# A change to a kernel

A Trainium2 kernel in Tile for eight cores. Each change is traced through the code before it is run; then its result is given, and at the end why.

## The inputs

From the reference program:

~~~python
kernel_name = 'mk_adaln_d1_jaxref_r4_48d38d'
~~~

The reference program's inputs, by name, type and shape, before any split over the cores:

~~~text
L0_attn_x: bfloat16 [4, 1024, 256]
L0_attn_w_qkv: bfloat16 [768, 256]
L0_attn_b_qkv: bfloat16 [768]
L0_attn_w_o: bfloat16 [256, 256]
L0_attn_b_o: bfloat16 [256]
L0_ffn_gate_weight: bfloat16 [32, 256]
L0_ffn_e_score_correction_bias: bfloat16 [32]
L0_ffn_experts_gate_up: bfloat16 [32, 256, 256]
L0_ffn_experts_down: bfloat16 [32, 256, 128]
L0_ffn_shared_gate_w: bfloat16 [256, 256]
L0_ffn_shared_up_w: bfloat16 [256, 256]
L0_ffn_shared_down_w: bfloat16 [256, 256]
L0_c: bfloat16 [4, 256]
L0_wmod: bfloat16 [256, 1536]
~~~

## The kernel

This version passes the check below.

~~~python
import concourse.tile as tile
from concourse import mybir, bass
AF = mybir.ActivationFunctionType
ALU = mybir.AluOpType
AX = mybir.AxisListType
BF = mybir.dt.bfloat16
F16 = mybir.dt.float16
F32 = mybir.dt.float32
F32R = mybir.dt.float32r
B8 = ("core_a", "core_b", "hbm")
def input_shard_spec():
    return {
        "L0_attn_x": (("core_a", "core_b"), None, None),
        "L0_attn_w_qkv": ("hbm", None),
        "L0_attn_b_qkv": ("hbm",),
        "L0_c": (("core_a", "core_b"), None),
    }
def kernel(tc, ins, outs):
    nc = tc.nc
    x_d = ins["L0_attn_x"]
    with (
        tc.sbuf_pool(name="cst", bufs=1) as cst,
        tc.sbuf_pool(name="wrk", bufs=2) as wrk,
        tc.psum_pool(name="psS", bufs=2) as psS,
        tc.psum_pool(name="psG", bufs=3) as psG,
        tc.psum_pool(name="psO", bufs=1) as psO,
        tc.tile_pool(name="drm", bufs=2, space=bass.MemoryType.DRAM) as drm,
    ):
        x_sb = cst.tile([128, 8, 256], BF, name="x_sb")
        xv = x_d[0].rearrange("(t p) d -> p t d", p=128)
        nc.scalar.dma_start(out=x_sb[:, 0:4, :], in_=xv[:, 0:4, :])
        nc.sync.dma_start(out=x_sb[:, 4:8, :], in_=xv[:, 4:8, :])
        c_col = cst.tile([128, 2], BF, name="c_col")
        nc.scalar.dma_start(out=c_col[:], in_=ins["L0_c"][0].rearrange("(k p) -> p k", p=128))
        wmod = cst.tile([128, 2, 1536], BF, name="wmod")
        wmv = ins["L0_wmod"][:].rearrange("(k p) n -> p k n", p=128)
        nc.sync.dma_start(out=wmod[:, :, 0:512], in_=wmv[:, :, 0:512])
        wqT = cst.tile([128, 2, 384], BF, name="wqT")
        nc.sync.dma_start_transpose(wqT[:], ins["L0_attn_w_qkv"][:])
        b_row = cst.tile([1, 384], BF, name="b_row")
        nc.gpsimd.dma_start(out=b_row[:], in_=ins["L0_attn_b_qkv"][:].rearrange("(o n) -> o n", o=1))
        nc.sync.dma_start(out=wmod[:, :, 512:1536], in_=wmv[:, :, 512:1536])
        bo_b = cst.tile([128, 256], BF, name="bo_b")
        nc.gpsimd.dma_start(out=bo_b[:], in_=ins["L0_attn_b_o"][:].rearrange("(o n) -> o n", o=1).broadcast_to([128, 256]))
        eb_b = cst.tile([128, 32], BF, name="eb_b")
        nc.gpsimd.dma_start(out=eb_b[:], in_=ins["L0_ffn_e_score_correction_bias"][:].rearrange("(o n) -> o n", o=1).broadcast_to([128, 32]))
        xo = cst.tile([128, 4, 256], BF, name="xo")
        pid = nc.gpsimd.partition_id()
        nc.gpsimd.dma_start(out=xo[:], in_=x_d[0, bass.ds((pid % 2) * 512, 512), :].rearrange("(k p) d -> p k d", p=128))
        woT = cst.tile([128, 2, 256], BF, name="woT")
        nc.sync.dma_start_transpose(woT[:], ins["L0_attn_w_o"][:])
        gtT = cst.tile([128, 2, 32], BF, name="gtT")
        nc.sync.dma_start_transpose(gtT[:], ins["L0_ffn_gate_weight"][:])
        guT = cst.tile([128, 2, 34 * 256], BF, name="guT")
        dnT = cst.tile([128, 34 * 256], BF, name="dnT")
        guf = ins["L0_ffn_experts_gate_up"][:].rearrange("e i h -> (e i) h")
        dnf = ins["L0_ffn_experts_down"][:].rearrange("e o i -> (e o) i")
        for e in range(2):
            nc.sync.dma_start_transpose(guT[:, :, (32 + e) * 256:(32 + e) * 256 + 128], ins["L0_ffn_shared_gate_w"][e * 128:(e + 1) * 128, :])
            nc.sync.dma_start_transpose(guT[:, :, (32 + e) * 256 + 128:(33 + e) * 256], ins["L0_ffn_shared_up_w"][e * 128:(e + 1) * 128, :])
        nc.sync.dma_start_transpose(dnT[:, 32 * 256:34 * 256].rearrange("p (a f) -> p a f", a=2), ins["L0_ffn_shared_down_w"][:])
        for q in range(4):
            nc.sync.dma_start_transpose(guT[:, :, q * 2048:(q + 1) * 2048], guf[q * 2048:(q + 1) * 2048, :])
            nc.sync.dma_start_transpose(dnT[:, q * 2048:(q + 1) * 2048].rearrange("p (a f) -> p a f", a=1), dnf[q * 2048:(q + 1) * 2048, :])
        nc.scalar.preload_act_table_set("natural_log_exp_and_others")
        idf = cst.tile([128, 128], F32, name="idf")
        nc.vector.memset(idf[:], 0.0)
        nc.gpsimd.affine_select(out=idf[:], in_=idf[:], pattern=[[-1, 128]], compare_op=ALU.not_equal, fill=1.0, base=0, channel_multiplier=1)
        wq = cst.tile([128, 2, 8, 32], F32R, name="wq")
        wk = cst.tile([128, 2, 8, 32], F32R, name="wk")
        wv = cst.tile([128, 2, 8, 16], F32R, name="wv")
        nc.gpsimd.memset(wk[:].bitcast(F32), 0.0)
        nc.gpsimd.memset(wq[:].bitcast(F32), 0.0)
        E = cst.tile([128, 128], BF, name="E")
        nc.vector.memset(E[:], 0.0)
        for i in range(4):
            nc.vector.memset(E[32 * i:32 * i + 16, 32 * i + 16:32 * i + 17], 1.0)
        ones = cst.tile([128, 128], BF, name="ones")
        nc.vector.memset(ones[:], 1.0)
        onesf = cst.tile([128, 1], F32, name="onesf")
        nc.vector.memset(onesf[:], 1.0)
        eps = cst.tile([128, 1], F32, name="eps")
        nc.vector.memset(eps[:], 1e-5)
        tiny = cst.tile([128, 1], F32, name="tiny")
        nc.vector.memset(tiny[:], 1e-19)
        mhalf = cst.tile([128, 1], F32, name="mhalf")
        nc.vector.memset(mhalf[:], -0.5)
        OY = psO.tile([128, 512], F32, name="OY")
        nc.vector.memset(OY[:], 0.0)
        Ov = OY[:, 0:136].rearrange("p (h r d) -> p h r d", h=2, r=4)
        Yv = OY[:, 256:512]
        br2 = cst.tile([1, 2, 8, 32], BF, name="br2")
        nc.gpsimd.memset(br2[:], 0.0)
        nc.gpsimd.memset(br2[:, 1, :, 16:17], -1.0)
        V = cst.tile([128, 8, 8, 17], F16, name="V")
        nc.gpsimd.memset(V[:, :, :, 16:17], 1.0)
        idb = cst.tile([128, 128], BF, name="idb")
        nc.gpsimd.tensor_copy(idb[:], idf[:])
        nidx = cst.tile([128, 32], F32, name="nidx")
        nc.gpsimd.iota(nidx[:], pattern=[[-1, 32]], base=0, channel_multiplier=0, allow_small_or_imprecise_dtypes=True)
        nc.gpsimd.tensor_scalar(nidx[:], nidx[:], 1e-30, 0.0, op0=ALU.mult, op1=ALU.add)
        ec = cst.tile([128, 2], F32, name="ec")
        nc.scalar.activation(ec[:], c_col[:], AF.Exp, scale=-1.0)
        nc.vector.tensor_scalar(ec[:], ec[:], 1.0, None, op0=ALU.add)
        nc.vector.reciprocal(ec[:], ec[:])
        nc.vector.tensor_tensor(ec[:], ec[:], c_col[:], op=ALU.mult)
        sc2 = cst.tile([128, 2, 2], BF, name="sc2")
        nc.vector.tensor_copy(sc2[:, :, 0], ec[:])
        nc.vector.tensor_tensor(sc2[:, :, 1], ec[:], sc2[:, :, 0], op=ALU.subtract)
        mcol = cst.tile([128, 8], F32, name="mcol")
        def mod_cols(g):
            pm = psG.tile([128, 512], F32, name="pm", tag="gu")
            for n in range(4):
                blk = 6 * g + n
                for k in range(2):
                    nc.tensor.matmul(pm[:, 2 * n:2 * n + 2], lhsT=wmod[:, k, blk * 128:(blk + 1) * 128], rhs=sc2[:, k, :], start=(k == 0), stop=(k == 1))
            mtmp = wrk.tile([128, 8], F32, name="mtmp")
            nc.vector.tensor_copy(mtmp[:], pm[:, :8])
            mt = mtmp[:].rearrange("p (n t) -> p n t", t=2)
            nc.vector.tensor_tensor(mcol[:, 4 * g:4 * g + 4], mt[:, :, 0], mt[:, :, 1], op=ALU.add)
            nc.vector.tensor_scalar(mcol[:, 4 * g + 2:4 * g + 4], mcol[:, 4 * g + 2:4 * g + 4], 1.0, None, op0=ALU.add)
        mod_cols(0)
        wqv = wqT[:].rearrange("p k (h c) -> p k h c", c=48)
        for k in range(2):
            nc.gpsimd.tensor_copy(wk[:, k, :, 0:16], wqv[:, k, :, 16:32])
        for k in range(2):
            nc.gpsimd.tensor_scalar(wq[:, k, :, 0:16], wqv[:, k, :, 0:16], 0.25, 0.0, op0=ALU.mult, op1=ALU.add)
        for k in range(2):
            nc.gpsimd.tensor_copy(wv[:, k, :, :], wqv[:, k, :, 32:48])
        brv = b_row[:].rearrange("o (h c) -> o h c", c=48)
        nc.gpsimd.tensor_scalar(br2[:, 0, :, 0:16], brv[:, :, 0:16], 0.25, 0.0, op0=ALU.mult, op1=ALU.add)
        nc.gpsimd.tensor_copy(br2[:, 1, :, 0:16], brv[:, :, 16:32])
        bv = cst.tile([1, 128], BF, name="bv")
        nc.gpsimd.tensor_copy(bv[:].rearrange("o (h c) -> o h c", c=16), brv[:, :, 32:48])
        pb = psG.tile([128, 512], F32, name="pb", tag="gu")
        for n in range(4):
            qk, qd = n // 2, n % 2
            nc.tensor.matmul(pb[:, n:n + 1], lhsT=br2[:, qk, qd * 4:qd * 4 + 4, :], rhs=ones[0:1, 0:1], start=True, stop=True)
        nc.tensor.matmul(pb[:, 4:5], lhsT=E[:], rhs=ones[:, 0:1], start=True, stop=True)
        bcol = cst.tile([128, 5], F32, name="bcol")
        nc.vector.tensor_copy(bcol[:], pb[:, :5])
        rmask = cst.tile([128, 1], F32, name="rmask")
        nc.vector.tensor_scalar(rmask[:], bcol[:, 4:5], 1.0 / 16, None, op0=ALU.mult)
        st = cst.tile([128, 8, 6], F32, name="st")
        mv = cst.tile([128, 8, 2], F32, name="mv")
        rstd = cst.tile([128, 8], F32, name="rstd")
        nmr = cst.tile([128, 8], F32, name="nmr")
        z = wrk.tile([128, 8, 256], F32, name="z", tag="big")
        E0 = wrk.tile([128, 4096], F32R, name="E0", tag="ev", bufs=1)
        hT = E0[:, 0:2048].rearrange("p (k n) -> p k n", k=2)
        early = [E0[:, 2048 + 512 * i:2560 + 512 * i].bitcast(F32) for i in range(4)]
        def ln_stats(hf):
            h4 = slice(4 * hf, 4 * hf + 4)
            for t in range(4 * hf, 4 * hf + 4):
                nc.vector.bn_stats(st[:, t, :], x_sb[:, t, :])
            for t in range(4 * hf, 4 * hf + 4):
                nc.vector.bn_aggr(mv[:, t, :], st[:, t, :])
            nc.scalar.activation(rstd[:, h4], mv[:, h4, 1], AF.Ln, bias=eps[:])
            nc.scalar.activation(rstd[:, h4], rstd[:, h4], AF.Exp, scale=-0.5)
            nc.vector.scalar_tensor_tensor(nmr[:, h4], in0=mv[:, h4, 0], scalar=-1.0, in1=rstd[:, h4], op0=ALU.mult, op1=ALU.mult)
        def ln_apply(hf):
            pz = psS.tile([128, 2, 512], F32, name="pz", tag="S")
            for i in range(4):
                t = 4 * hf + i
                if i % 2 == 0:
                    nc.scalar.activation(z[:, t, :], x_sb[:, t, :], AF.Identity, scale=rstd[:, t:t + 1], bias=nmr[:, t:t + 1])
                else:
                    nc.gpsimd.tensor_scalar(z[:, t, :], x_sb[:, t, :], rstd[:, t:t + 1], nmr[:, t:t + 1], op0=ALU.mult, op1=ALU.add)
                for k in range(2):
                    nc.tensor.transpose(pz[:, k, i * 128:(i + 1) * 128], z[:, t, k * 128:(k + 1) * 128], idf[:])
            sl = slice(hf * 512, hf * 512 + 512)
            nc.scalar.activation(hT[:, 0, sl], pz[:, 0, :], AF.Identity, scale=mcol[:, 2:3], bias=mcol[:, 0:1])
            nc.vector.tensor_scalar(hT[:, 1, sl], pz[:, 1, :], mcol[:, 3:4], mcol[:, 1:2], op0=ALU.mult, op1=ALU.add)
        ln_stats(0)
        ln_apply(0)
        ln_stats(1)
        ln_apply(1)
        KT = cst.tile([128, 2, 1024], F32R, name="KT")
        QT = cst.tile([128, 2, 1024], F32R, name="QT")
        hq = hT.rearrange("p k (s b a) -> p k a b s", b=2, a=8)
        def proj_k(qd, kmh, hf):
            sl = slice(hf * 512, hf * 512 + 512)
            pk = psG.tile([128, 512], F32, name="pk", tag="gu")
            for k in range(2):
                nc.tensor.matmul(pk[:], lhsT=wk[:, k, qd * 4:qd * 4 + 4, :], rhs=hT[:, k, sl], start=(k == 0), stop=(k == 1))
            if qd == 0:
                nc.scalar.activation(KT[:, qd, sl], pk[:], AF.Identity, bias=bcol[:, 2 + qd:3 + qd])
            else:
                nc.vector.tensor_scalar(KT[:, qd, sl], pk[:], bcol[:, 2 + qd:3 + qd], None, op0=ALU.add)
            nc.vector.tensor_reduce(kmh[:, 0, hf:hf + 1], KT[:, qd, sl], axis=AX.X, op=ALU.max)
            nc.vector.tensor_reduce(kmh[:, 1, hf:hf + 1], KT[:, qd, sl], axis=AX.X, op=ALU.min)
        def key_range(kmh):
            km = wrk.tile([128, 2], F32, name="km")
            nc.vector.tensor_tensor(km[:, 0:1], kmh[:, 0, 0:1], kmh[:, 0, 1:2], op=ALU.max)
            nc.vector.tensor_tensor(km[:, 1:2], kmh[:, 1, 0:1], kmh[:, 1, 1:2], op=ALU.min)
            nc.vector.tensor_tensor(km[:], km[:], km[:], op=ALU.mult)
            Ek = wrk.tile([128, 2, 128], BF, name="Ek")
            for i in range(2):
                nc.vector.tensor_scalar(Ek[:, i, :], E[:], km[:, i:i + 1], km[:, i:i + 1], op0=ALU.mult, op1=ALU.mult)
            return Ek
        def proj_q(qd, hf):
            pq = psG.tile([128, 512], F32, name="pq", tag="gu")
            for r2 in range(2):
                o = pq[:].rearrange("p (a b s) -> p a b s", a=4, b=2)[:, :, r2, :]
                for k in range(2):
                    nc.tensor.matmul(o, lhsT=wq[:, k, qd * 4:qd * 4 + 4, :], rhs=hq[:, k, hf * 4:hf * 4 + 4, r2, :], start=(k == 0), stop=(k == 1))
            q_sb = early[hf]
            nc.scalar.activation(q_sb, pq[:], AF.Identity, bias=bcol[:, qd:qd + 1])
            q2 = wrk.tile([128, 512], F32, name="q2", bufs=1)
            nc.scalar.activation(q2[:], q_sb, AF.Square)
            q4 = wrk.tile([128, 3, 512], BF, name="q4")
            if qd == 0:
                nc.scalar.activation(q4[:, 2, :], q2[:], AF.Square)
            else:
                nc.gpsimd.tensor_tensor(q4[:, 2, :], q2[:], q2[:], op=ALU.mult)
            nc.vector.scalar_tensor_tensor(q4[:, 0, :], in0=q_sb, scalar=0.0, in1=q4[:, 2, :], op0=ALU.is_gt, op1=ALU.mult)
            nc.gpsimd.tensor_tensor(q4[:, 1, :], q4[:, 2, :], q4[:, 0, :], op=ALU.subtract)
            return q_sb, q4
        def calc_c(qd, hf, q_sb, q4, Ek):
            pc = psG.tile([128, 512], F32, name="pc", tag="gu")
            for i in range(2):
                nc.tensor.matmul(pc[:], lhsT=Ek[:, i, :], rhs=q4[:, i, :], start=(i == 0), stop=(i == 1))
            c1 = early[2 + hf]
            nc.scalar.activation(c1, pc[:], AF.Ln, bias=tiny[:])
            nc.scalar.activation(c1, c1, AF.Exp, scale=0.25)
            nc.vector.scalar_tensor_tensor(QT[:, qd, hf * 512:hf * 512 + 512], in0=c1, scalar=rmask[:], in1=q_sb, op0=ALU.mult, op1=ALU.add)
        def proj_v(g):
            pv = psG.tile([128, 4, 128], F32, name="pv", tag="gu")
            for i in range(4):
                t = 4 * g + i
                for k in range(2):
                    nc.tensor.matmul(pv[:, i, :], lhsT=hT[:, k, t * 128:(t + 1) * 128], rhs=wv[:, k, :, :], start=(k == 0), stop=False)
                nc.tensor.matmul(pv[:, i, :], lhsT=ones[0:1, :], rhs=bv[:], start=False, stop=True)
            for i in range(4):
                nc.vector.tensor_copy(V[:, 4 * g + i, :, 0:16], pv[:, i, :].rearrange("p (h d) -> p h d", d=16))
        kmh0 = cst.tile([128, 2, 2], F32, name="kmh0")
        kmh1 = cst.tile([128, 2, 2], F32, name="kmh1")
        proj_k(0, kmh0, 0)
        proj_k(0, kmh0, 1)
        qh0 = proj_q(0, 0)
        Ek0 = key_range(kmh0)
        calc_c(0, 0, *qh0, Ek0)
        proj_v(0)
        proj_v(1)
        qh1 = proj_q(0, 1)
        calc_c(0, 1, *qh1, Ek0)
        KTs = cst.tile([128, 2, 1024], F32R, name="KTs")
        QTs = cst.tile([128, 2, 1024], F32R, name="QTs")
        def prep():
            mod_cols(1)
            yield
            gtr = cst.tile([128, 2, 32], F32R, name="gtr")
            nc.gpsimd.tensor_copy(gtr[:], gtT[:])
            scb = wrk.tile([128, 2, 2, 128], BF, name="scb", bufs=1)
            for k in range(2):
                for j in range(2):
                    nc.gpsimd.tensor_scalar(scb[:, k, j, :], ones[:], sc2[:, k, j:j + 1], 0.0, op0=ALU.mult, op1=ALU.add)
            yield
            gab = []
            for n, off in ((0, 512), (1, 1280)):
                pg = psG.tile([128, 512], F32, name="pg", tag="gu")
                for k in range(2):
                    for j in range(2):
                        nc.tensor.matmul(pg[:, :256], lhsT=scb[:, k, j, :], rhs=wmod[:, k, off:off + 256], start=(k + j == 0), stop=(k + j == 2))
                yield
                gr = wrk.tile([128, 256], F32, name="gr", bufs=1)
                nc.vector.tensor_copy(gr[:], pg[:, :256])
                sg = wrk.tile([128, 256], F32, name="sg", bufs=1)
                nc.gpsimd.tensor_scalar(sg[:], gr[:], 0.0, 2.0, op0=ALU.is_ge, op1=ALU.mult)
                ab = wrk.tile([128, 256], F32, name="ab", bufs=1)
                nc.gpsimd.tensor_scalar(ab[:], gr[:], -1.0, 0.25, op0=ALU.mult, op1=ALU.max)
                yield
                nc.vector.tensor_tensor(ab[:], ab[:], gr[:], op=ALU.max)
                gt = cst.tile([128, 256], F32, name=f"g{n}")
                nc.vector.scalar_tensor_tensor(gt[:], in0=sg[:], scalar=-1.0, in1=ab[:], op0=ALU.add, op1=ALU.mult)
                gab.append(gt)
                yield
            wo2 = cst.tile([128, 2, 256], F32R, name="wo2")
            for k in range(2):
                nc.gpsimd.tensor_tensor(wo2[:, k, :], woT[:, k, :], gab[0][:], op=ALU.mult)
            gabo = wrk.tile([128, 256], F32, name="gabo", bufs=1)
            nc.gpsimd.tensor_tensor(gabo[:], gab[0][:], bo_b[:], op=ALU.mult)
            for k in range(4):
                nc.gpsimd.tensor_tensor(xb[:, k, :], xo[:, k, :], gabo[:], op=ALU.add)
            sml.update(gtr=gtr, gb=gab[1], wo2=wo2)
        def prep_q1():
            for hf in range(2):
                sl = slice(hf * 512, hf * 512 + 512)
                pk = psG.tile([128, 512], F32, name="pk", tag="gu")
                for k in range(2):
                    nc.tensor.matmul(pk[:], lhsT=wk[:, k, 4:8, :], rhs=hT[:, k, sl], start=(k == 0), stop=(k == 1))
                yield
                nc.vector.tensor_scalar(KT[:, 1, sl], pk[:], bcol[:, 3:4], None, op0=ALU.add)
                yield
                nc.vector.tensor_reduce(kmh1[:, 0, hf:hf + 1], KT[:, 1, sl], axis=AX.X, op=ALU.max)
                nc.vector.tensor_reduce(kmh1[:, 1, hf:hf + 1], KT[:, 1, sl], axis=AX.X, op=ALU.min)
            qs = []
            for hf in range(2):
                pq = psG.tile([128, 512], F32, name="pq", tag="gu")
                for r2 in range(2):
                    o = pq[:].rearrange("p (a b s) -> p a b s", a=4, b=2)[:, :, r2, :]
                    for k in range(2):
                        nc.tensor.matmul(o, lhsT=wq[:, k, 4:8, :], rhs=hq[:, k, hf * 4:hf * 4 + 4, r2, :], start=(k == 0), stop=(k == 1))
                yield
                q_sb = early[hf]
                nc.vector.tensor_scalar(q_sb, pq[:], bcol[:, 1:2], None, op0=ALU.add)
                q2 = wrk.tile([128, 512], F32, name="q2", bufs=1)
                nc.gpsimd.tensor_tensor(q2[:], q_sb, q_sb, op=ALU.mult)
                q4 = wrk.tile([128, 3, 512], BF, name="q4")
                nc.gpsimd.tensor_tensor(q4[:, 2, :], q2[:], q2[:], op=ALU.mult)
                qs.append((q_sb, q4))
                yield
            Ek1 = key_range(kmh1)
            for q_sb, q4 in qs:
                yield
                nc.vector.scalar_tensor_tensor(q4[:, 0, :], in0=q_sb, scalar=0.0, in1=q4[:, 2, :], op0=ALU.is_gt, op1=ALU.mult)
                nc.gpsimd.tensor_tensor(q4[:, 1, :], q4[:, 2, :], q4[:, 0, :], op=ALU.subtract)
            yield
            c1s = []
            for hf, (q_sb, q4) in enumerate(qs):
                yield
                pc = psG.tile([128, 512], F32, name="pc", tag="gu")
                for i in range(2):
                    nc.tensor.matmul(pc[:], lhsT=Ek1[:, i, :], rhs=q4[:, i, :], start=(i == 0), stop=(i == 1))
                c1 = early[2 + hf]
                nc.scalar.activation(c1, pc[:], AF.Ln, bias=tiny[:])
                nc.scalar.activation(c1, c1, AF.Exp, scale=0.25)
                c1s.append(c1)
            for hf, (q_sb, q4) in enumerate(qs):
                yield
                nc.vector.scalar_tensor_tensor(QT[:, 1, hf * 512:hf * 512 + 512], in0=c1s[hf], scalar=rmask[:], in1=q_sb, op0=ALU.mult, op1=ALU.add)
            swap(1)
        def swap(qd):
            for T, Ts in ((KT, KTs), (QT, QTs)):
                for g in range(2):
                    nc.sync.dma_start(out=Ts[64 * g:64 * g + 64, qd, :].bitcast(F32), in_=T[64 - 64 * g:128 - 64 * g, qd, :].bitcast(F32))
        sml = {}
        xb = cst.tile([128, 4, 256], F32, name="xb")
        mine = cst.tile([128, 4, 256], BF, name="mine")
        den = cst.tile([128, 4, 2, 8], F32, name="den")
        x1s = cst.tile([128, 4, 256], F32, name="x1s")
        def out_proj(p, a):
            pa = psG.tile([128, 512], F32, name="pa", tag="gu")
            for h in range(2):
                nc.tensor.transpose(pa[:, h * 128:(h + 1) * 128], a[:, h].rearrange("p r d -> p (r d)"), idf[:])
            aT = wrk.tile([128, 2, 2, 64], F32R, name="aT")
            nc.vector.tensor_copy(aT[:].rearrange("p b h s -> p h b s"), pa[:, :256].rearrange("p (h b s) -> p h b s", h=2, b=2))
            po = psG.tile([128, 512], F32, name="po", tag="gu")
            for r2 in range(2):
                nc.tensor.matmul(po[:, :256], lhsT=aT[:, r2].rearrange("p h s -> p (h s)"), rhs=sml["wo2"][:, r2, :], start=(r2 == 0), stop=(r2 == 1))
            nc.vector.tensor_tensor(x1s[:, p, :], po[:, :256], xb[:, p, :], op=ALU.add)
        def S_emit(u):
            p, hf = u // 8, u // 4 % 2
            qd = p // 2
            S = [psS.tile([128, 1024], F32, name="S", tag="S") for _ in range(2)]
            Ps = []
            sl = slice(hf * 512, hf * 512 + 512)
            for g in range(2):
                t = 2 * (u % 4) + g
                for h in range(2):
                    if p == 0 or g == 0:
                        b, K, Q = 64 * (p % 2) + 32 * h, KT, QT
                    else:
                        b, K, Q = 64 * (1 - p % 2) + 32 * h, KTs, QTs
                    nc.tensor.matmul(S[g][:, h * 512:h * 512 + 512], lhsT=K[b:b + 32, qd, t * 128:(t + 1) * 128], rhs=Q[b:b + 32, qd, sl], start=True, stop=True)
            for g in range(2):
                P = wrk.tile([128, 2, 512], BF, name="P", bufs=4)
                nc.scalar.activation(P[:].rearrange("p a b -> p (a b)"), S[g][:], AF.Exp)
                Ps.append(P)
            return Ps
        def AV_emit(u, Ps):
            p = u // 8
            for g in range(2):
                t = 2 * (u % 4) + g
                for h in range(2):
                    for r in range(4):
                        nc.tensor.matmul(Ov[:, h, r, :], lhsT=Ps[g][:, h, r * 128:(r + 1) * 128], rhs=V[:, t, 2 * p + h, :],
                                         start=False, stop=(t == 7), skip_group_check=True)
        avals = {}
        def half_end(p, hf):
            if hf == 0:
                avals[p] = wrk.tile([128, 2, 8, 16], F32, name="a")
            a = avals[p]
            oc = wrk.tile([128, 2, 4, 17], F32, name="oc")
            nc.vector.tensor_copy(oc[:], Ov)
            nc.vector.memset(OY[:, 0:136], 0.0)
            nc.gpsimd.tensor_copy(den[:, p, hf, :].rearrange("p (h r) -> p h r", h=2), oc[:, :, :, 16])
            rec = wrk.tile([128, 2, 4], F32, name="rec")
            nc.vector.reciprocal(rec[:], oc[:, :, :, 16])
            for h in range(2):
                nc.vector.tensor_tensor(a[:, h, 4 * hf:4 * hf + 4, :], oc[:, h, :, 0:16],
                                        rec[:, h].rearrange("p (r o) -> p r o", o=1).broadcast_to([128, 4, 16]), op=ALU.mult)
        chunk = {}
        def chain(p):
            a = avals[p]
            yield "S"
            pa = psG.tile([128, 512], F32, name="pa", tag="gu")
            for h in range(2):
                nc.tensor.transpose(pa[:, h * 128:(h + 1) * 128], a[:, h].rearrange("p r d -> p (r d)"), idf[:])
            yield "W"
            aT = wrk.tile([128, 2, 2, 64], F32R, name="aT")
            nc.vector.tensor_copy(aT[:].rearrange("p b h s -> p h b s"), pa[:, :256].rearrange("p (h b s) -> p h b s", h=2, b=2))
            yield "S"
            x1 = x1s[:, p, :]
            po = psG.tile([128, 512], F32, name="po", tag="gu")
            for r2 in range(2):
                nc.tensor.matmul(po[:, :256], lhsT=aT[:, r2].rearrange("p h s -> p (h s)"), rhs=sml["wo2"][:, r2, :], start=(r2 == 0), stop=(r2 == 1))
            yield "W"
            nc.vector.tensor_tensor(x1, po[:, :256], xb[:, p, :], op=ALU.add)
            yield
            s6 = wrk.tile([128, 6], F32, name="s6")
            nc.vector.bn_stats(s6[:], x1)
            yield
            m2 = wrk.tile([128, 2], F32, name="m2")
            nc.vector.bn_aggr(m2[:], s6[:])
            yield
            ve = wrk.tile([128, 1], F32, name="ve")
            nc.vector.tensor_scalar(ve[:], m2[:, 1:2], 1e-5, None, op0=ALU.add)
            rs = wrk.tile([128, 1], F32, name="rs")
            nc.gpsimd.tensor_tensor(rs[:], ve[:], mhalf[:], op=ALU.pow)
            yield "W"
            z2 = wrk.tile([128, 256], F32, name="z2")
            nc.vector.tensor_scalar(z2[:], x1, m2[:, 0:1], rs[:], op0=ALU.subtract, op1=ALU.mult)
            yield "S"
            pz2 = psG.tile([128, 512], F32, name="pz2", tag="gu")
            h2r = wrk.tile([128, 2, 128], F32R, name="h2r")
            h2 = wrk.tile([128, 2, 128], BF, name="h2")
            for k in range(2):
                nc.tensor.transpose(pz2[:, k * 128:(k + 1) * 128], z2[:, k * 128:(k + 1) * 128], idf[:])
            yield "W"
            for k in range(2):
                nc.vector.tensor_scalar(h2r[:, k, :], pz2[:, k * 128:(k + 1) * 128], mcol[:, 6 + k:7 + k], mcol[:, 4 + k:5 + k], op0=ALU.mult, op1=ALU.add)
            nc.gpsimd.tensor_copy(h2[:], h2r[:])
            chunk[p] = dict(h2=h2)
            yield "S"
            pr = psG.tile([128, 512], F32, name="pr", tag="gu")
            for k in range(2):
                nc.tensor.matmul(pr[:, :32], lhsT=h2r[:, k, :], rhs=sml["gtr"][:, k, :], start=(k == 0), stop=(k == 1))
            sc = wrk.tile([128, 32], F32, name="sc")
            nc.scalar.activation(sc[:], pr[:, :32], AF.Exp, scale=-1.0)
            queue.extend((p, n) for n in range(17))
            yield "S"
            nc.vector.tensor_scalar(sc[:], sc[:], 1.0, None, op0=ALU.add)
            yield
            nc.vector.reciprocal(sc[:], sc[:])
            yield
            sf = wrk.tile([128, 32], F32, name="sf")
            nc.vector.tensor_tensor(sf[:], sc[:], eb_b[:], op=ALU.add)
            yield
            gs = wrk.tile([128, 8], F32, name="gs")
            nc.vector.tensor_reduce(gs[:], sf[:].rearrange("p (g e) -> p g e", e=4), axis=AX.X, op=ALU.max)
            yield
            m8 = wrk.tile([128, 8], F32, name="m8")
            nc.vector.max(m8[:], gs[:])
            yield
            gm = wrk.tile([128, 8], F32, name="gm")
            nc.vector.tensor_scalar(gm[:], gs[:], m8[:, 3:4], None, op0=ALU.is_ge)
            yield
            nc.vector.tensor_tensor(sf[:].rearrange("p (g e) -> p g e", e=4), sf[:].rearrange("p (g e) -> p g e", e=4),
                                    gm[:].rearrange("p (g o) -> p g o", o=1).broadcast_to([128, 8, 4]), op=ALU.mult)
            yield
            nc.vector.tensor_tensor(sf[:], sf[:], nidx[:], op=ALU.add)
            yield
            m8b = wrk.tile([128, 8], F32, name="m8b")
            nc.vector.max(m8b[:], sf[:])
            yield
            wsum = wrk.tile([128, 1], F32, name="wsum")
            w = wrk.tile([128, 32], F32, name="w")
            nc.vector.scalar_tensor_tensor(w[:], in0=sf[:], scalar=m8b[:, 5:6], in1=sc[:], op0=ALU.is_ge, op1=ALU.mult, accum_out=wsum[:])
            yield
            nc.vector.tensor_scalar(wsum[:], wsum[:], 1e-20, None, op0=ALU.add)
            yield
            nc.vector.reciprocal(wsum[:], wsum[:])
            yield
            cmb = wrk.tile([128, 32], BF, name="cmb")
            nc.vector.tensor_scalar(cmb[:], w[:], wsum[:], 1.25, op0=ALU.mult, op1=ALU.mult)
            yield "S"
            pt = psG.tile([128, 1024], BF, name="pt", tag="gu")
            nc.tensor.transpose(pt[:32, :128], cmb[:], idb[:])
            yield "W"
            cT = wrk.tile([32, 128], BF, name="cT")
            nc.vector.tensor_copy(cT[:], pt[:32, :128])
            cb = cbs[p % 2]
            if p < 3:
                cd = drm.tile([32, 128], BF, name="cd")
                nc.sync.dma_start(out=cd[:], in_=cT[:])
                for g in range(2):
                    nc.sync.dma_start(out=cb[:, 16 * g:16 * g + 16, :], in_=cd[16 * g:16 * g + 16, :].rearrange("(o e) t -> o e t", o=1).broadcast_to([128, 16, 128]))
                for _ in range(6):
                    yield "S"
            else:
                yield "S"
                for g in range(8):
                    if g % 2 == 0:
                        pcb = psS.tile([128, 2, 4, 128], F32, name="pcb", tag="S")
                    for e in range(4):
                        nc.tensor.matmul(pcb[:, g % 2, e, :], lhsT=idb[0:32, 4 * g + e:4 * g + e + 1].broadcast_to([32, 128]), rhs=cT[:], start=True, stop=True)
                    nc.scalar.activation(cb[:, 4 * g:4 * g + 4, :], pcb[:, g % 2], AF.Identity)
                    if g % 2 == 1:
                        yield "S"
            chunk[p].update(cb=cb, ready=True)
        cbs = [wrk.tile([128, 32, 128], BF, name=f"cb{i}", tag="big") for i in range(2)]
        queue = []
        half = []
        pend = []
        chains = []
        stuck = [None]
        def drip(n=1):
            for _ in range(n):
                if not chains or stuck[0] == "S":
                    return
                stuck[0] = next(chains[0], "E")
                if stuck[0] == "E":
                    chains.pop(0)
                    stuck[0] = None
        def hop():
            if stuck[0] == "S":
                stuck[0] = None
                drip()
        def pair(p, n):
            j = ([16] + list(range(16)))[n]
            h2 = chunk[p]["h2"]
            G = psG.tile([128, 2, 2, 128], F32, name="G", tag="gu")
            for gu in range(2):
                for e in range(2):
                    for k in range(2):
                        o = (2 * j + e) * 256 + gu * 128
                        nc.tensor.matmul(G[:, gu, e, :], lhsT=guT[:, k, o:o + 128], rhs=h2[:, k, :], start=(k == 0), stop=(k == 1))
            th = wrk.tile([128, 256], BF, name="th", bufs=3)
            g2 = G[:, 0].rearrange("p e t -> p (e t)")
            nc.scalar.activation(th[:], g2, AF.Tanh, scale=0.5)
            w1 = wrk.tile([128, 256], BF, name="w1", bufs=3)
            nc.vector.scalar_tensor_tensor(w1[:], in0=th[:], scalar=1.0, in1=g2, op0=ALU.add, op1=ALU.mult)
            half.append((p, n, j, G, w1))
        def second():
            p, n, j, G, w1 = half.pop(0)
            u2 = G[:, 1].rearrange("p e t -> p (e t)")
            w2 = wrk.tile([128, 256], BF, name="w2", bufs=12)
            nc.vector.tensor_tensor(w2[:], w1[:], u2, op=ALU.mult)
            hc = wrk.tile([128, 256], BF, name="hc", bufs=6)
            if j < 16:
                cb = cbs[p % 2]
                weigh.append(lambda: nc.gpsimd.tensor_tensor(hc[:], w2[:], cb[:, 2 * j:2 * j + 2, :].rearrange("p e t -> p (e t)"), op=ALU.mult))
            else:
                weigh.append(lambda: nc.gpsimd.tensor_scalar(hc[:], w2[:], 0.5, 0.0, op0=ALU.mult, op1=ALU.add))
            pend.append([p, n, j, hc, 0])
        weigh = []
        def weights():
            k = 0
            for q in pend:
                if q[4] == 0 and weigh and (q[1] == 0 or "cb" in chunk[q[0]]) and k < 2:
                    weigh.pop(0)()
                    q[4] = 1
                    k += 1
                elif q[4] == 0:
                    break
                else:
                    q[4] += 1
        def down():
            p, n, j, hc, _ = pend.pop(0)
            for e in range(2):
                nc.tensor.matmul(Yv, lhsT=hc[:, e * 128:(e + 1) * 128], rhs=dnT[:, (2 * j + e) * 256:(2 * j + e + 1) * 256], start=False, stop=(n == 16 and e == 1), skip_group_check=True)
            if n == 16:
                yg = wrk.tile([128, 256], F32, name="yg")
                nc.vector.tensor_tensor(yg[:], Yv, sml["gb"][:], op=ALU.mult)
                if p < 3:
                    nc.vector.memset(Yv, 0.0)
                nc.gpsimd.tensor_tensor(mine[:, p, :], yg[:], x1s[:, p, :], op=ALU.add)
        def downs(most):
            for _ in range(most):
                if pend and pend[0][4] >= 2:
                    down()
        def moe_step():
            if queue and len(pend) + len(half) < 11 and all("cb" in chunk[q] for q in {v[0] for v in pend + half} - {queue[0][0]}):
                pair(*queue.pop(0))
            if len(half) > 1 or (half and not queue):
                second()
            weights()
        pr0 = prep()
        pr1 = prep_q1()
        swap(0)
        with tc.manual_schedule(engines={mybir.EngineType.PE, mybir.EngineType.Activation, mybir.EngineType.DVE}):
            Ps = {0: S_emit(0)}
            for u in range(32):
                if u + 1 < 32:
                    Ps[u + 1] = S_emit(u + 1)
                if u < 8:
                    for _ in range(3):
                        next(pr1, None)
                drip(7)
                moe_step()
                moe_step()
                AV_emit(u, Ps.pop(u))
                downs(3)
                if u < 8:
                    next(pr0, None)
                    next(pr0, None)
                if u % 4 == 3:
                    half_end(u // 8, u // 4 % 2)
                if u % 8 == 7:
                    chains.append(chain(u // 8))
                hop()
            while chains or queue or half or pend:
                drip(7)
                moe_step()
                hop()
                drip(7)
                moe_step()
                downs(3)
                hop()
        every = wrk.tile([128, 4, 8, 256], BF, name="every", tag="ev", bufs=1)
        ov = outs[0][:].rearrange("b s d -> (b s) d").rearrange("(r k p) f -> p k r f", r=8, k=4)
        with tc.collective(replica_groups=[list(range(8))], shared_outs=[every[:]], sems=4) as cc:
            for k in range(4):
                cc.remote_dma_broadcast_einops(every[:, k], mine[:, k], remote_sem=cc.sems[k], repeat="R p f -> S p R f")
            for k in range(4):
                cc.wait_inc(cc.sems[k], 16, acquire=[every[:, k]])
        for k in range(4):
            nc.sync.dma_start(out=ov[:, k], in_=every[:, k])
~~~

## The check

Each version is built for the chip and then run in the instruction-level simulator with its race detector on. The run must end, and the outputs must be finite and agree with the reference within bounds. A version can fail by a data race, a semaphore race, a deadlock, NaN or inf, wrong values, a read of memory that it has not written, or a refusal by the build. The simulator fills memory that was never written with NaN and refuses most reads of bytes that still belong to an earlier tile. Tile gives a tile its slot at its first write; tiles of one tag take their slots in the order in which the code first writes them, while other ready work may be reordered; a deadlock over slots is found when the kernel is built.

## Change 1, to the kernel above

~~~diff
--- before.py
+++ after.py
@@ -422,6 +422,8 @@
             z2 = wrk.tile([128, 256], F32, name="z2")
             nc.vector.tensor_scalar(z2[:], x1, m2[:, 0:1], rs[:], op0=ALU.subtract, op1=ALU.mult)
             yield "S"
+            if p < 3:
+                yield "S"
             pz2 = psG.tile([128, 512], F32, name="pz2", tag="gu")
             h2r = wrk.tile([128, 2, 128], F32R, name="h2r")
             h2 = wrk.tile([128, 2, 128], BF, name="h2")
@@ -475,6 +477,8 @@
             cmb = wrk.tile([128, 32], BF, name="cmb")
             nc.vector.tensor_scalar(cmb[:], w[:], wsum[:], 1.25, op0=ALU.mult, op1=ALU.mult)
             yield "S"
+            if p < 3:
+                yield "S"
             pt = psG.tile([128, 1024], BF, name="pt", tag="gu")
             nc.tensor.transpose(pt[:32, :128], cmb[:], idb[:])
             yield "W"
@@ -486,17 +490,16 @@
                 nc.sync.dma_start(out=cd[:], in_=cT[:])
                 for g in range(2):
                     nc.sync.dma_start(out=cb[:, 16 * g:16 * g + 16, :], in_=cd[16 * g:16 * g + 16, :].rearrange("(o e) t -> o e t", o=1).broadcast_to([128, 16, 128]))
-                for _ in range(6):
+                for _ in range(2):
                     yield "S"
             else:
                 yield "S"
-                for g in range(8):
-                    if g % 2 == 0:
-                        pcb = psS.tile([128, 2, 4, 128], F32, name="pcb", tag="S")
-                    for e in range(4):
-                        nc.tensor.matmul(pcb[:, g % 2, e, :], lhsT=idb[0:32, 4 * g + e:4 * g + e + 1].broadcast_to([32, 128]), rhs=cT[:], start=True, stop=True)
-                    nc.scalar.activation(cb[:, 4 * g:4 * g + 4, :], pcb[:, g % 2], AF.Identity)
-                    if g % 2 == 1:
+                for g in range(4):
+                    pcb = psS.tile([128, 8, 128], F32, name="pcb", tag="S")
+                    for e in range(8):
+                        nc.tensor.matmul(pcb[:, e, :], lhsT=idb[0:32, 8 * g + e:8 * g + e + 1].broadcast_to([32, 128]), rhs=cT[:], start=True, stop=True)
+                    nc.scalar.activation(cb[:, 8 * g:8 * g + 8, :], pcb[:], AF.Identity)
+                    if g == 1:
                         yield "S"
             chunk[p].update(cb=cb, ready=True)
         cbs = [wrk.tile([128, 32, 128], BF, name=f"cb{i}", tag="big") for i in range(2)]
@@ -568,7 +571,7 @@
                 nc.gpsimd.tensor_tensor(mine[:, p, :], yg[:], x1s[:, p, :], op=ALU.add)
         def downs(most):
             for _ in range(most):
-                if pend and pend[0][4] >= 2:
+                if pend and pend[0][4] >= 4:
                     down()
         def moe_step():
             if queue and len(pend) + len(half) < 11 and all("cb" in chunk[q] for q in {v[0] for v in pend + half} - {queue[0][0]}):
@@ -584,19 +587,19 @@
             for u in range(32):
                 if u + 1 < 32:
                     Ps[u + 1] = S_emit(u + 1)
-                if u < 8:
-                    for _ in range(3):
+                AV_emit(u, Ps.pop(u))
+                if u < 15:
+                    for _ in range(2 if u < 5 else 1):
                         next(pr1, None)
                 drip(7)
+                if u % 4 == 3:
+                    half_end(u // 8, u // 4 % 2)
                 moe_step()
                 moe_step()
-                AV_emit(u, Ps.pop(u))
                 downs(3)
-                if u < 8:
+                if u < 7:
                     next(pr0, None)
                     next(pr0, None)
-                if u % 4 == 3:
-                    half_end(u // 8, u // 4 % 2)
                 if u % 8 == 7:
                     chains.append(chain(u // 8))
                 hop()
~~~

### Trace

1. Hunks in order.
 - `chain`: an extra `yield "S"` for `p < 3` before `pz2`, and another before `pt`.
 - After the `cd` DMAs, `range(6)` of `yield "S"` becomes `range(2)`.
 - For `p == 3`, `pcb` becomes `[128, 8, 128]` F32 in `psS` tag "S". There are four rounds, one ACT copy per tile, and a yield only at `g == 1`.
 - `downs`: the threshold goes from 2 to 4, which lengthens the life of `hc` (bufs=6).
 - Main loop: `AV_emit` moves up, `half_end` moves before the MoE steps, `pr1` is stepped 2 per trip for u<5 and then 1 up to u=14, and `pr0` stops after u=6.

2. Does `prep_q1` finish before `KT/QT[:,1]` are needed?
 - Yields: 4 in the key loop, 4 in the query loop, 2 around q4, 1 alone, 2 in the `pc` loop, 2 in the `QT` loop. That is 15, so 16 calls run it to its end, `swap(1)` included.
 - Supply: 5*2 + 10*1 = 20. Call 10 falls at u=4, call 16 at u=10.
 - The first reader is `S_emit(16)`, issued at the top of u=15. `KTs/QTs[:,1]` are written by `swap(1)` at u=10, so every byte has its writer first in code order.

3. Does `prep` finish? It has 2 + 3*2 = 8 yields, so 9 calls. Two per trip end it at u=4, inside `u < 7`. `sml` and `xb` are first read by chain 0 after u=8, and `mcol[:,4:8]` is written by call 1.

4. Can "gu" (3 slots) jam under manual order?
 - `pk` opens and is read by calls 1,2 (u=0) and 3,4 (u=1). `pq` does so by 5,6 (u=2) and 7,8 (u=3). Each `pc` opens and is read inside one call (13, 14).
 - `pg` of n=1 opens at call 6 of `prep` (u=2) and is read at call 7 (u=3), with one `pq` opened between: two at most.
 - Later, a chain tile is opened by `hop` and read in that same step (`pr`) or by the following `drip(7)`, which comes before any `pair`. `half` holds at most two `G`.
 - At u=8, `pc` of call 14 meets no open chain tile, since chain 0 only reaches its first "S" there. Three slots are enough.

5. Chain timing by hand for p<3. The yields run 1 S, 2 W, 3 S, 4 W, 5-7 plain, 8 W, 9 S, 10 S, 11 W, 12 S, 13 S, 14-25 plain, 26 S, 27 S, 28 W, 29 S, 30 S, end.
 - Chain 0: u=8 takes 1,2; u=9 takes 3,4; u=10 takes 5-10; u=11 takes 11; u=12 takes 12,13 (queue filled); u=13 takes 14; u=14 takes 15-21; u=15 takes 22-27; u=16 takes 28; u=17 takes 29,30; u=18 ends and sets "cb".
 - Chain 1 runs from u=19 to u=29. Chain 2 starts at u=30.

6. Is a slot of `a` (bufs=2) reused too early? `half_end(2,0)` at u=19 takes the slot of `a[0]`, transposed at u=8. `half_end(3,0)` at u=27 takes that of `a[1]`, transposed at the hop of u=19. Both transposes precede in code order.

7. Does the threshold of 4 overrun `hc`?
 - Chain 0's pairs begin at u=13. Only n=0 is weighed before "cb"; it counts 1 at u=13, 3 at u=14, 5 at u=15, and goes down then. Pairs stop at 11 outstanding, n=1..11.
 - u=19 weighs n=1..4. u=20 weighs n=5..8. At the end of u=20 the counts are 4,4,3,3,2,2,1,1, so n=1,2 go down.
 - Eight weighed entries are alive against six slots: n=7 and n=8 wait for the downs of n=1 and n=2, which the code issues later. This is a genuine slot wait and needs a cycle test.

8. Cycle test.
 - `down` of n=1 on PE needs `hc` of n=1 (already writable) and the PE work before it: `S_emit(21)`, `AV_emit(20)`, the chain's `po`, pairs. None reads `hc` of n=7 or 8.
 - Could DVE hold PE through `w2` (bufs=12)? A new `w2` needs the multiply that reads the `w2` twelve back. `len(pend) + len(half) < 11` before each pair means at most 11 are outstanding, so that older entry's `down` was already issued. No edge leads to the blocked multiplies.
 - Pool is not in the `manual_schedule` engine set, so a ready Pool op such as `rs` or the `h2` copy can pass a multiply that waits for its slot.
 - u=21 then sends down n=3,4,5 and u=22 sends 6,7,8; the backlog drains. No cycle.

9. Does Python's loop end? Each `moe_step` calls `weights`, which raises the count of every weighed entry, so any head reaches 4 once its "cb" exists. The gate on earlier chunks' "cb" opens because chains run independently of the queue. It terminates.

10. Is `cb` overwritten while old multiplies are unissued? These are closures that read `cbs[p % 2]` when popped.
 - Chunk 2 writes `cbs[0]` at its yield 29. With two drips and two hops per tail trip, that is trip 4. Chunk 0 has all 17 weighed by about u=25.
 - Chunk 3 writes `cbs[1]` about tail trip 9. Chunk 1's "cb" arrives at u=29; weighing at up to 4 per trip, with pairs let in by 2-3 downs, is over by about trip 4 or 5.
 - The shortening from 6 to 2 yields leaves this margin wide. `h2` (bufs=2) for chunk 3 is written at about trip 7, after chunk 1's last pair.

11. Is the new `pcb` legal?
 - 8*128*4 = 4096 bytes, two banks, the same as `S`. Each matmul writes 128 columns inside one bank with `start=True, stop=True`. The Trainium skill's PSUM page says `first_mm` clears bits of the bank and not data, and nothing accumulates here.
 - The largest column is 8*3+7 = 31, within 32. ACT reads 1024 elements over two banks, as the exp of `S` does. The destination `cb[:, 8g:8g+8, :]` has the same shape, and g=0..3 covers all 32 experts.
 - Rounds 2 and 3 reuse slots whose ACT copies were issued earlier.

12. Does the `AV_emit`/`half_end` move break `OY`?
 - The order is now AV(u), `half_end`, then `downs`, and AV(u+1) next trip. `oc` copies `Ov` after all eight key tiles of the half, then `memset` clears columns 0:136 before the next AV.
 - `Yv` keeps its own columns 256:512, and no matmul into `OY` uses `start=True`. The PSUM page's zero-seed idiom holds for these sums. Accesses to the one bank from PE and DVE are ordered by the tile dependencies.
 - `P` has 4 slots: two for u and two for u+1, with AV(u) issued before `S_emit(u+2)`.

13. Weighing: the riskiest new access is the seventh and eighth `hc` write at u=20. It is closed by the in-order downs of n=1,2, which depend on nothing behind it, and by the limit of 11 against `w2`'s 12. The arithmetic is unaltered and every producer still precedes its reader. The forecast is a pass, with a slot deadlock as the residual risk.

Verdict before the run: it passes the check (chance of passing: 88 in 100).

### Result

The version passed the check.

## Why change 1 passed

A near version read memory that it had not written, or went out of bounds:

~~~text
concourse.bass_interp.WorkerFailure: Worker process crashed during simulation: 1 (exit code 1), 2 (exit code 1), 3 (exit code 1), 4 (exit code 1), 5 (exit code 1), 6 (exit code 1), 7 (exit code 1), 8 (exit code 1)
Worker 1 raised RuntimeError: Attempt to read data for sbuf tensor KTs_382 (id: 55) accessed memory that's uninitialized
(The other workers' errors are in this exception's `raised`, and on stderr.)
~~~

From that version to this one:

~~~diff
--- before.py
+++ after.py
@@ -491,15 +491,14 @@
                 for g in range(2):
                     nc.sync.dma_start(out=cb[:, 16 * g:16 * g + 16, :], in_=cd[16 * g:16 * g + 16, :].rearrange("(o e) t -> o e t", o=1).broadcast_to([128, 16, 128]))
-                for _ in range(6):
+                for _ in range(2):
                     yield "S"
             else:
                 yield "S"
-                for g in range(8):
-                    if g % 2 == 0:
-                        pcb = psS.tile([128, 2, 4, 128], F32, name="pcb", tag="S")
-                    for e in range(4):
-                        nc.tensor.matmul(pcb[:, g % 2, e, :], lhsT=idb[0:32, 4 * g + e:4 * g + e + 1].broadcast_to([32, 128]), rhs=cT[:], start=True, stop=True)
-                    nc.scalar.activation(cb[:, 4 * g:4 * g + 4, :], pcb[:, g % 2], AF.Identity)
-                    if g % 2 == 1:
+                for g in range(4):
+                    pcb = psS.tile([128, 8, 128], F32, name="pcb", tag="S")
+                    for e in range(8):
+                        nc.tensor.matmul(pcb[:, e, :], lhsT=idb[0:32, 8 * g + e:8 * g + e + 1].broadcast_to([32, 128]), rhs=cT[:], start=True, stop=True)
+                    nc.scalar.activation(cb[:, 8 * g:8 * g + 8, :], pcb[:], AF.Identity)
+                    if g == 1:
                         yield "S"
             chunk[p].update(cb=cb, ready=True)
@@ -591,5 +590,6 @@
                 AV_emit(u, Ps.pop(u))
                 if u < 15:
-                    next(pr1, None)
+                    for _ in range(2 if u < 5 else 1):
+                        next(pr1, None)
                 drip(7)
                 if u % 4 == 3:
~~~

The easiest break is the pacing of `prep_q1`. It has 4 + 4 + 2 + 1 + 2 + 2 = 15 yields, and the second half of `QT[:, 1]` and `swap(1)` come after the last one, so it needs 16 calls.

`for _ in range(2 if u < 5 else 1)` under `if u < 15` gives 5*2 + 10*1 = 20 calls. Call 16 falls at u=10. The first quad-1 reader, `S_emit(16)`, is issued at the top of u=15.

The near version had a single `next(pr1, None)` per trip: 15 calls, u=0 to 14. It stopped at the last yield, so `swap(1)` never ran and `KTs[:, 1]` had no writer. `S_emit(16)` has p=2. Its g=0 matmuls read `KT`, which is written, while g=1 takes `KTs`. Worker 1's message names `KTs_382` as uninitialized. It does not name the reading instruction; but the g=1 matmuls of `S_emit` are the only code that reads `KTs`, and `swap(0)` fills all of `KTs[:, 0]`, so the unwritten bytes are in `KTs[:, 1]`.

The rule comes from the code (a generator with 15 yields finishes on call 16) and from the message (this read of unwritten bytes of `KTs` was refused).

On a chip. No chip run of this version is shown, and a pass in the simulator leaves that open.

The trace in hindsight. The forecast was right. Step 2 decided it: 15 yields, 16 calls, 20 supplied, call 16 at u=10, first reader issued at u=15. All of these recount, and the near version's 15 calls miss by one.

One detail of step 8 is false: it puts the chain's `po` among the PE work before the down of n=1. At u=20 chain 1's `po` is issued by `hop()`, after `downs(3)`; only its `pa`, from the hop of u=19, comes before. One PE item fewer in front of the down leaves the step's conclusion standing.

Steps 7 and 8 stop short of the peak. Before the downs of u=21, n=3 to 12 are weighed, ten entries against six `hc` slots. The pass settles that this wait closes no cycle at build. Step 8's remark that a ready Pool op can pass a blocked multiply rests on the printed engine set, which leaves Pool out, and on the check's statement that other ready work may be reordered; nothing shown prints the order that Pool took.

To carry over. When a generator's pacing inside an unrolled loop is changed, count its yields plus one against the calls supplied, and check that the last call comes before the first reader of what follows its last yield.
